# Warm-up matmuls on TensorE between the router phase and the expert phase of a gated cross-attention and mixture-of-experts kernel

A Trainium2 kernel in raw Bass, reviewed for correctness before it was run.

## The reference

~~~python
import numpy as np
import jax
import jax.numpy as jnp
def _softmax(x, axis=-1):
    return jax.nn.softmax(x, axis=axis)
def _gelu(x):
    return jax.nn.gelu(x, approximate=True)
def _silu(x):
    return jax.nn.silu(x)
def _sigmoid(x):
    return jax.nn.sigmoid(x)
def _layernorm(x, axis=-1, eps=1e-05):
    m = jnp.mean(x, axis=axis, keepdims=True)
    v = jnp.var(x, axis=axis, keepdims=True)
    return (x - m) / jnp.sqrt(v + eps)
def _scatter_add(tgt, idx, src, axis=0):
    return tgt.at[idx].add(src)
def _segment_sum(src, seg, n):
    return jax.ops.segment_sum(src, seg, n)
kernel_name = 'mk_flamingo_gated_d1_seqx_r8_79acd5'
def setup_inputs(seed: int=0):
    np.random.seed(seed)
    _w = jnp.asarray
    def _rec_inputs():
        import jax
        import jax.numpy as jnp
        _rk = jax.random.key(seed)
        x = -0.0002928 + 1 * jax.random.normal(jax.random.fold_in(_rk, 1), (2, 512, 128), jnp.float32)
        _lenS = 512 - jax.random.randint(jax.random.fold_in(_rk, 7), (2,), 0, max(1, 512 // 4) + 1, jnp.int32)
        _lenS2 = 154 - jax.random.randint(jax.random.fold_in(_rk, 8), (2,), 0, max(1, 154 // 4) + 1, jnp.int32)
        _ctx_1024P = jax.random.normal(jax.random.fold_in(_rk, 11), (2, 16, 128), jnp.float32)
        _ctx_1024c = jax.random.dirichlet(jax.random.fold_in(_rk, 511), 0.3 * jnp.ones((16,), jnp.float32), (2, 154))
        _ctx_1024t = jnp.einsum('bsk,bkd->bsd', _ctx_1024c, _ctx_1024P)
        _ctx_1024t = _ctx_1024t * jax.lax.rsqrt(jnp.mean(jnp.square(_ctx_1024t)) + 1e-12) * 0.953939
        ctx_1024 = -1.39393e-06 + 0.999914 * (_ctx_1024t + 0.3 * jax.random.normal(jax.random.fold_in(_rk, 611), (2, 154, 128), jnp.float32))
        _g = jax.random.normal(jax.random.fold_in(_rk, 9001), (2, 1), jnp.float32)
        _g = jnp.sign(_g) * jnp.maximum(jnp.abs(_g), 1.0) + (_g == 0) * 1.0
        g_xattn = _g[0]
        g_ffn = _g[1]
        return (x, ctx_1024, g_xattn, g_ffn)
    x, ctx_1024, g_xattn, g_ffn = _rec_inputs()
    def _L0_xattn_setup():
        import jax, jax.numpy as jnp
        import numpy as np
        EMBED_DIM = 128
        NUM_HEADS = 16
        HEAD_DIM = EMBED_DIM // NUM_HEADS
        key = jax.random.key(seed)
        ks = jax.random.split(key, 7)
        B, S, E = (2, 256, EMBED_DIM)
        scale = 1.0 / np.sqrt(E)
        return {'query': jax.random.normal(ks[0], (B, S, E), dtype=jnp.float32), 'key': jax.random.normal(ks[1], (B, S, E), dtype=jnp.float32), 'value': jax.random.normal(ks[2], (B, S, E), dtype=jnp.float32), 'Wq': jax.random.normal(ks[3], (E, E), dtype=jnp.float32) * scale, 'Wk': jax.random.normal(ks[4], (E, E), dtype=jnp.float32) * scale, 'Wv': jax.random.normal(ks[5], (E, E), dtype=jnp.float32) * scale, 'Wo': jax.random.normal(ks[6], (E, E), dtype=jnp.float32) * scale}
    _L0_xattn_all = _L0_xattn_setup()
    _L0_xattn_in = {k: v for k, v in _L0_xattn_all.items() if k in ('Wq', 'Wk', 'Wv', 'Wo')}
    del _L0_xattn_all
    def _L0_ffn_setup():
        import jax, jax.numpy as jnp
        import numpy as np
        DIM = 128
        N_EXPERTS = 8
        TOPK = 2
        CAPACITY_FACTOR = 1.25
        B, S = (2, 256)
        def _moe(x, Wr, W1, b1, W2, b2):
            Bsz, Sl, D = x.shape
            E = Wr.shape[1]
            T = Bsz * Sl
            capacity = max(1, int(T * CAPACITY_FACTOR / E))
            xt = x.reshape(T, D)
            probs_full = jax.nn.softmax(xt @ Wr, axis=-1)
            topv, topi = jax.lax.top_k(probs_full, TOPK)
            topv = topv / jnp.sum(topv, axis=-1, keepdims=True)
            onehot = jax.nn.one_hot(topi, E, dtype=x.dtype)
            rank = jnp.cumsum(onehot, axis=0)
            keep = (rank <= capacity).astype(x.dtype) * onehot
            w = jnp.einsum('tk,tke->te', topv, keep)
            h = jax.nn.gelu(jnp.einsum('td,edf->etf', xt, W1) + b1[:, None, :], approximate=False)
            y = jnp.einsum('etf,efd->etd', h, W2) + b2[:, None, :]
            out = jnp.einsum('te,etd->td', w, y)
            return out.reshape(Bsz, Sl, D)
        key = jax.random.key(seed)
        ks = jax.random.split(key, 6)
        D, E, F = (DIM, N_EXPERTS, 4 * DIM)
        x = jax.random.normal(ks[0], (B, S, D), dtype=jnp.float32)
        Wr = jax.random.normal(ks[1], (D, E), dtype=jnp.float32) * (1.0 / np.sqrt(D))
        W1 = jax.random.normal(ks[2], (E, D, F), dtype=jnp.float32) * (1.0 / np.sqrt(D))
        b1 = jnp.zeros((E, F), dtype=jnp.float32)
        W2 = jax.random.normal(ks[3], (E, F, D), dtype=jnp.float32) * (1.0 / np.sqrt(F))
        b2 = jnp.zeros((E, D), dtype=jnp.float32)
        return {'x': x, 'Wr': Wr, 'W1': W1, 'b1': b1, 'W2': W2, 'b2': b2}
    _L0_ffn_all = _L0_ffn_setup()
    _L0_ffn_in = {k: v for k, v in _L0_ffn_all.items() if k in ('Wr', 'W1', 'b1', 'W2', 'b2')}
    del _L0_ffn_all
    return {'x': x, 'ctx_1024': ctx_1024, 'g_xattn': g_xattn, 'g_ffn': g_ffn, 'L0_xattn_Wq': _L0_xattn_in['Wq'], 'L0_xattn_Wk': _L0_xattn_in['Wk'], 'L0_xattn_Wv': _L0_xattn_in['Wv'], 'L0_xattn_Wo': _L0_xattn_in['Wo'], 'L0_ffn_Wr': _L0_ffn_in['Wr'], 'L0_ffn_W1': _L0_ffn_in['W1'], 'L0_ffn_b1': _L0_ffn_in['b1'], 'L0_ffn_W2': _L0_ffn_in['W2'], 'L0_ffn_b2': _L0_ffn_in['b2']}
def reference(x, ctx_1024, g_xattn, g_ffn, L0_xattn_Wq, L0_xattn_Wk, L0_xattn_Wv, L0_xattn_Wo, L0_ffn_Wr, L0_ffn_W1, L0_ffn_b1, L0_ffn_W2, L0_ffn_b2):
    import jax
    import jax.numpy as jnp
    def _L0_xattn_ref(query, key, value, Wq, Wk, Wv, Wo):
        import jax, jax.numpy as jnp
        import numpy as np
        EMBED_DIM = 128
        NUM_HEADS = 16
        HEAD_DIM = EMBED_DIM // NUM_HEADS
        B, Sq, E = query.shape
        Sk = key.shape[1]
        H, D = (NUM_HEADS, HEAD_DIM)
        def split_heads(x, S):
            return x.reshape(B, S, H, D).transpose(0, 2, 1, 3)
        Q = split_heads(query @ Wq.T, Sq)
        K = split_heads(key @ Wk.T, Sk)
        V = split_heads(value @ Wv.T, Sk)
        scores = jnp.einsum('bhqd,bhkd->bhqk', Q, K) / jnp.sqrt(jnp.float32(D))
        causal = jnp.tril(jnp.ones((Sq, Sk), dtype=bool))
        scores = jnp.where(causal[None, None, :, :], scores, -jnp.inf)
        attn = jax.nn.softmax(scores, axis=-1)
        attn = jnp.nan_to_num(attn, nan=0.0)
        out = jnp.einsum('bhqk,bhkd->bhqd', attn, V)
        out = out.transpose(0, 2, 1, 3).reshape(B, Sq, E)
        return out @ Wo.T
    def _L0_ffn_ref(x, Wr, W1, b1, W2, b2):
        import jax, jax.numpy as jnp
        import numpy as np
        DIM = 128
        N_EXPERTS = 8
        TOPK = 2
        CAPACITY_FACTOR = 1.25
        B, S = (2, 256)
        def _moe(x, Wr, W1, b1, W2, b2):
            Bsz, Sl, D = x.shape
            E = Wr.shape[1]
            T = Bsz * Sl
            capacity = max(1, int(T * CAPACITY_FACTOR / E))
            xt = x.reshape(T, D)
            probs_full = jax.nn.softmax(xt @ Wr, axis=-1)
            topv, topi = jax.lax.top_k(probs_full, TOPK)
            topv = topv / jnp.sum(topv, axis=-1, keepdims=True)
            onehot = jax.nn.one_hot(topi, E, dtype=x.dtype)
            rank = jnp.cumsum(onehot, axis=0)
            keep = (rank <= capacity).astype(x.dtype) * onehot
            w = jnp.einsum('tk,tke->te', topv, keep)
            h = jax.nn.gelu(jnp.einsum('td,edf->etf', xt, W1) + b1[:, None, :], approximate=False)
            y = jnp.einsum('etf,efd->etd', h, W2) + b2[:, None, :]
            out = jnp.einsum('te,etd->td', w, y)
            return out.reshape(Bsz, Sl, D)
        return _moe(x, Wr, W1, b1, W2, b2)
    x = x + jnp.tanh(g_xattn[0]) * _L0_xattn_ref(_layernorm(x, axis=-1), ctx_1024, ctx_1024, L0_xattn_Wq, L0_xattn_Wk, L0_xattn_Wv, L0_xattn_Wo)
    x = x + jnp.tanh(g_ffn[0]) * _L0_ffn_ref(_layernorm(x, axis=-1), L0_ffn_Wr, L0_ffn_W1, L0_ffn_b1, L0_ffn_W2, L0_ffn_b2)
    return x
_drawn_inputs = setup_inputs
def setup_inputs(seed=0):
    import zlib
    import numpy as np
    out = dict(_drawn_inputs(seed))
    spreads = {'L0_ffn_b1': (0.0, 0.1), 'L0_ffn_b2': (0.0, 0.1)}
    factors = {}
    for name, (base, spread) in spreads.items():
        noise = np.random.default_rng([zlib.crc32(name.encode()), seed]).standard_normal(out[name].shape)
        drawn = base * np.exp(spread * noise) if base else spread * noise
        out[name] = jnp.asarray(drawn.astype(out[name].dtype))
    for name, factor in factors.items():
        out[name] = (out[name] * factor).astype(out[name].dtype)
    return out
~~~

## The kernel before

This version passed the check below.

Parts that the change does not touch are left out, as marked.

~~~python
from contextlib import ExitStack
import concourse.bass as bass
from concourse import mybir
F32 = mybir.dt.float32
F32R = mybir.dt.float32r
BF16 = mybir.dt.bfloat16
F16 = mybir.dt.float16
U32 = mybir.dt.uint32
ALU = mybir.AluOpType
ACT = mybir.ActivationFunctionType
AX = mybir.AxisListType
P = 128
B, S, D = 2, 512, 128
C = 154
H, HD = 16, 8
T = B * S
NT = T // P
QT = S // P
C1 = C - P
CP = P + 32
Q1 = S - P
E, F = 8, 512
FC = F // P
TOPK = 2
CAP = max(1, int(T * 1.25 / E))
SLOTS = TOPK * CAP
ST = -(-SLOTS // P)
LAST = SLOTS - (ST - 1) * P
ROW = 132
SCALE = float(HD) ** -0.5
NEG = -1e30
EPS = 1e-5
FAR = 8192.0
OW = HD + 1
NG = 4 * B
VW = 32
SPLIT_FIRST = 4
PRODUCTS = ((0, 0), (0, 1), (1, 0))
def groups_of_heads(qt):
    if qt == 0:
        return [(4 * n, 4, P) for n in range(4)]
    return [(0, 3, C), (3, 3, C), (6, 3, C), (9, 3, C), (12, 2, C), (14, 2, C)]
def build(nc, x, ctxT, gx, gf, wqT, wkT, wvT, woT, wr, w1, b1T, w2, b2T, out):
    with ExitStack() as stack:
        def sb(name, shape, dt=F32):
            return stack.enter_context(nc.sbuf_tensor(name, shape, dt))
        def psum(name, shape, dt=F32):
            return stack.enter_context(nc.psum_tensor(name, shape, dt))
        def sem(name):
            return stack.enter_context(nc.semaphore(name))
        slots = nc.dram_tensor("slots", (E * SLOTS, ROW), F32, kind="Internal").ap()
        results = nc.dram_tensor("results", (TOPK * T, D), F32, kind="Internal").ap()
        X = sb("X", [P, NT, D])
        CT = sb("CT", [P, B, P + 4 * 32])
        WQ, WK, WV, WO = (sb(n, [P, D]) for n in ("WQ", "WK", "WV", "WO"))
        WR = sb("WR", [P, E])
        W1 = sb("W1", [P, 2, F])
        B1 = sb("B1", [P, E, FC])
        W2 = sb("W2", [P, 2, FC, D])
        B2 = sb("B2", [P, E])
        G = sb("G", [P, 2])
        zeros = sb("zeros", [P, D])
        slot0 = sb("slot0", [P, ROW])
        identf = sb("identf", [P, P])
        identb = sb("identb", [P, P], BF16)
        identr = sb("identr", [P, P], F32R)
        head_mask = sb("head_mask", [P, 4, 4])
        block_mask = sb("block_mask", [P, 4])
        minus_raw = sb("minus_raw", [P, 4, 2])
        minus_one = sb("minus_one", [P, 1])
        pack_q = sb("pack_q", [P, 2, 4, 4, 4, HD], F32R)
        mask_q = sb("mask_q", [P, 4, P], BF16)
        mask_k0 = sb("mask_k0", [P, P], BF16)
        mask_k1 = sb("mask_k1", [P, 32], BF16)
        fold = sb("fold", [P, 4, OW])
        upto = sb("upto", [P, P], BF16)
        ones = sb("ones", [P, P], BF16)
        expert_no = sb("expert_no", [P, E])
        base = sb("base", [P, TOPK, E])
        choice_row = sb("choice_row", [P, ST])
        half = sb("half", [P, NT])
        stats = sb("stats", [P, NT, 6])
        mean_var = sb("mean_var", [P, NT, 2])
        rstd = sb("rstd", [P, NT])
        xn_all = sb("xn_all", [P, 2 * NT * D])
        xn = xn_all[:, 0:NT * D].rearrange("p (n d) -> p n d", n=NT)
        xnT = xn_all[:, NT * D:2 * NT * D].rearrange("p (b q) -> p b q", b=B)
        q_all = sb("q_all", [P, 2 * B * S], F32R)
        qT = q_all[:, :].rearrange("p (w b q) -> p w b q", w=2, b=B)
        kT = sb("kT", [P, B, CP])
        kT_part = sb("kT_part", [P, 2, B, CP], F32R)
        shared = sb("shared", [P, B * H * C + B * 4 * P], F32R)
        kTr = shared[:, 0:B * H * C].rearrange("p (b h k) -> p b h k", b=B, h=H)
        q_pack_all = sb("q_pack_all", [P, 4 * B * S], F32R)
        q_pack = q_pack_all[:, :].rearrange("p (i b q) -> p i b q", i=4, b=B)
        pack_k = q_pack_all[:, 0:2 * 4 * P].rearrange("p (w i j s d) -> p w i j s d", w=2, i=4, j=4, s=4)
        w1_all = sb("w1_all", [P, E * 2 * F], F32R)
        k_pack = w1_all[:, SPLIT_FIRST * 2 * F:SPLIT_FIRST * 2 * F + 4 * B * CP].rearrange(
            "p (i b k) -> p i b k", i=4, b=B)
        k1 = shared[:, B * H * C:B * H * C + B * 4 * P].rearrange("p (b i j k) -> p b i j k", b=B, i=4, j=4)
        v0 = sb("v0", [P, B, H, VW])
        v1 = sb("v1", [P, B, 4, 4, VW])
        top = sb("top", [P, QT, H, 4 * HD], F32R)
        p0_all = sb("p0_all", [P, 2 * 4 * S])
        p0 = p0_all[:, :].rearrange("p (t j q) -> p t j q", t=2, j=4)
        p1 = sb("p1", [P, 2, Q1])
        parts_all = sb("parts_all", [P, 2 * 2 * 4 * S], F16)
        pack_raw = parts_all[:, 0:2 * 2 * 2 * 4 * P].bitcast(F32).rearrange(
            "p (k w i j s d) -> p k w i j s d", k=2, w=2, i=4, j=4, s=4)
        w_late = p0_all[:, :].rearrange("p (e w f) -> p e w f", e=E - SPLIT_FIRST, w=2)
        oT = sb("oT", [P, 2, S])
        inv = sb("inv", [P, NG, QT, 4])
        attn = sb("attn", [P, QT, 4, 4, HD])
        attnT = CT[:, :, :].rearrange("p b k -> p (b k)")
        gate = sb("gate", [P, 2])
        x1 = X
        rows = sb("rows", [P, NT, ROW])
        rowsT = sb("rowsT", [P, S])
        logits = sb("logits", [P, NT, E])
        best = sb("best", [P, NT, E])
        best_at = sb("best_at", [P, NT, E], U32)
        chosen = sb("chosen", [P, NT, TOPK])
        onehot = sb("onehot", [P, NT, TOPK, E], BF16)
        diff = sb("diff", [P, NT])
        ediff = sb("ediff", [P, NT])
        weight = sb("weight", [P, NT, TOPK])
        picked = sb("picked", [P, NT * TOPK, E])
        rank = sb("rank", [P, NT * TOPK])
        first = sb("first", [P, NT * TOPK])
        over = sb("over", [P, NT * TOPK])
        slot_of = sb("slot_of", [P, NT * TOPK], U32)
        xs = parts_all[:, 0:2 * E * ST * ROW].bitcast(F32).rearrange("p (e n r) -> p e n r", e=E, n=ST)
        xsT = q_all[:, 0:2 * 2 * SLOTS].rearrange("p (t w s) -> p t w s", t=2, w=2)
        hT = p0_all[:, 0:2 * FC * SLOTS].rearrange("p (t c s) -> p t c s", t=2, c=FC)
        hT_part = shared[:, 0:2 * 2 * FC * SLOTS].rearrange("p (t w c s) -> p t w c s", t=2, w=2, c=FC)
        w1_part = w1_all[:, :].rearrange("p (e w f) -> p e w f", e=E, w=2)
        w2_low = sb("w2_low", [P, SPLIT_FIRST, 2, FC, D], F32R)
        w2_high = q_pack_all[:, 0:(E - SPLIT_FIRST) * 2 * FC * D].rearrange(
            "p (e w c d) -> p e w c d", e=E - SPLIT_FIRST, w=2, c=FC)
        def w1_whole(e):
            return W1[:, e % 2] if e < SPLIT_FIRST else w_late[:, e - SPLIT_FIRST, 0]
        def w2_whole(e):
            return W2[:, e % 2] if e < SPLIT_FIRST else w_late[:, e - SPLIT_FIRST, 1].rearrange(
                "p (c d) -> p c d", c=FC)
        def w2_part(e):
            return w2_low[:, e] if e < SPLIT_FIRST else w2_high[:, e - SPLIT_FIRST]
        y = p1[:, :, :].rearrange("p t (n d) -> p t n d", d=D)
        gelu_first = sb("gelu_first", [P, 1])
        yT = sb("yT", [P, 2, ST * P])
        result_of = sb("result_of", [P, E, ST], U32)
        yk = xn_all[:, :].rearrange("p (n k d) -> p n k d", k=TOPK, n=NT)
        fin = X
        sc = psum("sc", [P, 4, 512])
        sc1 = psum("sc1", [P, 512])
        av = psum("av", [P, 512])
        turn = [psum(f"turn{n}", [P, 512]) for n in range(2)]
        x_in = [sem(f"x_in{b}") for b in range(B)]
        ctx_in, ctx_rep, wk_in, wv_in, wq_in, wo_in, small_in = (
            sem(n) for n in ("ctx_in", "ctx_rep", "wk_in", "wv_in", "wq_in", "wo_in", "small_in"))
        w_in = [sem(f"w_in{e}") for e in range(E)]
        pool_step = sem("pool_step")
        zero_ready = sem("zero_ready")
        consts1, consts2, consts3 = sem("consts1"), sem("consts2"), sem("consts3")
        laid = sem("laid")
        vec_step = sem("vec_step")
        var_ready, rstd_ready, xn_ready = sem("var_ready"), sem("rstd_ready"), sem("xn_ready")
        kv_ps, kT_ready, v_ready = (sem(n) for n in ("kv_ps", "kT_ready", "v_ready"))
        minus_ready, k_packed_ps, k_packed = sem("minus_ready"), sem("k_packed_ps"), sem("k_packed")
        q_packed_ps, q_packed = sem("q_packed_ps"), sem("q_packed")
        kT_split, kTr_first, kTr_ready, k_ready = sem("kT_split"), sem("kTr_first"), sem("kTr_ready"), sem("k_ready")
        xnT_ps, xnT_ready, q_ps, q_high, q_ready = (
            sem(n) for n in ("xnT_ps", "xnT_ready", "q_ps", "q_high", "q_ready"))
        turn_full, turn_free = sem("turn_full"), sem("turn_free")
        pack_raw_ready, pack_ready = sem("pack_raw_ready"), sem("pack_ready")
        sc_full, sc_free, pv_done = sem("sc_full"), sem("sc_free"), sem("pv_done")
        oT_ready = sem("oT_ready")
        w_high, w_split, w_late_split = sem("w_high"), sem("w_split"), sem("w_late_split")
        fold_made = sem("fold_made")
        cleared = sem("cleared")
# ... lines 180 to 182 left out
        diff_ready, ediff_ready = sem("diff_ready"), sem("ediff_ready")
        sent = sem("sent")
        xs_in = [sem(f"xs_in{e}") for e in range(E)]
        xsT_high = sem("xsT_high")
# ... lines 187 to 198 left out
        LATER = [(1, 0), (2, 0), (1, 1), (2, 1), (1, 2), (2, 2), (1, 3), (1, 4), (2, 3), (2, 4)]
        NPIECES = 4
        BESIDE = [(6, 0, 1), (7, 0, 2)]
        BEHIND = [(5, 0, 0), (7, 0, 3), (8, 0, 4)]
# ... lines 203 to 206 left out
        FIRST_HEADS = 6
# ... lines 208 to 211 left out
        turns = shares[0] * ["maximum"] + [("pack", 0)]
        for g in range(NG + 2):
            turns += ["maximum" for n in range(3) for _ in maxima_beside(g, n)]
            turns += [("fold", g - 2)] if g >= 2 else []
            turns += ["maximum" for _ in maxima_beside(g, 3)]
            turns += ["after" for when, _, _ in BESIDE if when == g]
            turns += [("pack", g + 1)] if g + 1 < NG else []
            turns += ["after" for when, _, _ in BEHIND if when == g]
        def fold_use(g):
# ... lines 221 to 223 left out
        def _(sp):
# ... lines 225 to 240 left out
            for e in range(E):
                if 2 <= e < SPLIT_FIRST:
                    sp.wait_ge(w_split, e - 1)
                if e == SPLIT_FIRST:
                    sp.wait_ge(pv_done, NG)
                sp.dma_start(w1_whole(e), w1[e]).then_inc(w_in[e], 16)
                sp.dma_start(w2_whole(e), w2[e].rearrange("(c p) d -> p c d", p=P)).then_inc(w_in[e], 16)
            sp.wait_ge(sent, 16 * NT * TOPK)
            for e in range(E):
                full = slots[e * SLOTS:e * SLOTS + (ST - 1) * P, :].rearrange("(n p) r -> p n r", p=P)
# ... lines 251 to 264 left out
        def _(pool):
# ... lines 266 to 293 left out
            def root(tiles, n):
                pool.wait_ge(var_ready, n)
                nc.gpsimd.tensor_tensor(rstd[:, slice(*tiles)], mean_var[:, slice(*tiles), 1],
                                        half[:, slice(*tiles)], ALU.pow).then_inc(rstd_ready, 1)
            step(pool.memset(mask_q[:, :, :], 0.0))
            pool.affine_select(out=mask_q[:, :, :], in_=mask_q[:, :, :], compare_op=ALU.is_ge, fill=NEG,
                               base=0, pattern=[[0, 4], [-1, P]], channel_multiplier=1)
            pool.tensor_copy(identr[:, :], identf[:, :])
            pool.tensor_copy(identb[:, :], identf[:, :]).then_inc(consts2, 1)
            root((0, QT), 1)
            pool.wait_ge(ctx_in, 32)
# ... lines 305 to 349 left out
            pool.iota(expert_no[:, :], pattern=[[1, E]], base=0, channel_multiplier=0,
                      allow_small_or_imprecise_dtypes=True)
            pool.iota(base[:, :, :], pattern=[[CAP, TOPK], [SLOTS, E]], base=-1, channel_multiplier=0,
                      allow_small_or_imprecise_dtypes=True)
            pool.memset(rows[:, :, D:ROW], 0.0)
            pool.memset(choice_row[:, 0:1], 0.0)
            step(pool.memset(choice_row[:, 1:ST], 1.0))
            step(pool.memset(choice_row[0:CAP - P, 1:2], 0.0))
            pool.iota(rows[:, :, D], pattern=[[TOPK * P, NT]], base=0, channel_multiplier=TOPK,
                      allow_small_or_imprecise_dtypes=True).then_inc(consts3, 1)
            def split_weights(n):
                e = n // 2
# ... lines 362 to 372 left out
            for k, (t0, t1) in enumerate(blocks):
                pool.wait_ge(slot_ready, k + 1)
                for c in range(TOPK * t0, TOPK * t1):
# ... lines 376 to 378 left out
                    nc.gpsimd.indirect_dma_start(
                        out=slots, out_offset=bass.IndirectOffsetOnAxis(ap=slot_of[:, c:c + 1], axis=0),
                        in_=rows[:, c // TOPK, :], in_offset=None,
                        bounds_check=E * SLOTS - 1, oob_is_err=False).then_inc(sent, 16)
            pool.wait_ge(result_rows, 2)
            for e in range(E):
# ... lines 385 to 392 left out
        def _(act):
# ... lines 394 to 397 left out
            def turned_rows(b):
                act.wait_ge(xnT_ps, b + 1)
                act.activation(xnT[:, b, :], sc[:, b, :], ACT.Copy).then_inc(xnT_ready, 1)
            def high_queries(b):
                act.wait_ge(q_ps, b + 1)
                act.activation(qT[:, 0, b, :], sc[:, 2 + b, :], ACT.Copy).then_inc(q_high, 1)
            def packing(n):
                act.wait_ge(pack_raw_ready, n + 1)
# ... lines 406 to 440 left out
            def copy_values(g):
# ... lines 442 to 444 left out
                act.activation(oT[:, g % 2, :], av[:, :], ACT.Copy).then_inc(oT_ready, 1)
            for g in range(NG):
                t = g % 2
                if g >= 2:
                    act.wait_ge(pv_done, g - 1)
                for pair in range(2):
                    heads = slice(2 * pair, 2 * pair + 2)
                    act.wait_ge(sc_full, 3 * g + pair + 1)
                    act.activation(p0[:, t, heads, :], sc[:, heads, :], ACT.Exp,
                                   scale=SCALE).then_inc(sc_free, 1)
                if g + 1 < NG:
                    pack(g + 1)
                act.wait_ge(sc_full, 3 * g + 3)
                act.activation(p1[:, t, :], sc1[:, 0:Q1], ACT.Exp, scale=SCALE).then_inc(sc_free, 1)
                if g >= 1:
                    copy_values(g - 1)
            copy_values(NG - 1)
            for e in range(SPLIT_FIRST, E):
                high_weights(e)
# ... lines 464 to 480 left out
            for e in range(E):
# ... lines 482 to 487 left out
                for c in range(FC):
                    act.wait_ge(h_ps, FC * e + c + 1)
                    act.activation(hT[:, e % 2, c, :], sc[:, c, 0:SLOTS], ACT.Gelu,
                                   bias=B1[:, e, c:c + 1]).then_inc(h_ready, 1)
                if e:
# ... lines 493 to 502 left out
        def _(pe):
# ... lines 504 to 516 left out
            pe.wait_ge(wk_in, 16)
            pe.matmul(sc1[:, 0:B * CP], WK[:, :], CT[:, :, 0:CP], start=True, stop=True).then_inc(kv_ps, 1)
            def queries(b):
                pe.wait_ge(xnT_ready, b + 1)
                pe.matmul(sc[:, 2 + b, :], WQ[:, :], xnT[:, b, :], start=True, stop=True).then_inc(q_ps, 1)
            def turn_rows(b):
                pe.wait_ge(xn_ready, b + 1)
                for t in range(QT):
                    mm = pe.transpose(sc[:, b, t * P:t * P + P], xn[:, QT * b + t, :], identf[:, :])
                mm.then_inc(xnT_ps, 1)
            pe.wait_ge(wq_in, 16)
# ... lines 528 to 542 left out
            def maxima(todo):
                for b, qt, h0, nh, keys in todo:
# ... lines 545 to 549 left out
                    mm = pe.matmul(o, qT[:, 0, b, qt * P:qt * P + P], kTr[:, b, h0:h0 + nh, 0:keys],
                                   start=True, stop=(qt >= 2), skip_group_check=True)
                    if qt == 0:
                        mm = pe.matmul(o, identb[:, :], mask_q[:, 0:nh, :], start=False, stop=True,
                                       skip_group_check=True)
                    if qt == 1:
                        mm = pe.matmul(o[:, :, P:C], identb[:, :], mask_q[:, 0:nh, 0:C1], start=False,
                                       stop=True, skip_group_check=True)
                    mm.then_inc(turn_full, 1)
            def pack_dims(b, i, ps):
                for part in range(2):
                    pe.matmul(ps, pack_q[:, part, i].rearrange("p j s d -> p (j s d)"), qT[:, part, b, :],
                              start=(part == 0), stop=False, skip_group_check=True)
            def pack_maxima(i, ps):
                for t in range(QT):
                    mm = pe.matmul(ps[:, t * P:t * P + P],
                                   top[:, t, 4 * i:4 * i + 4, :].rearrange("p j s -> p (j s)"), identr[:, :],
                                   start=False, stop=True, skip_group_check=True)
                return mm
            def scores(g, pair):
                b, i = divmod(g, 4)
                pe.wait_ge(q_packed, g + 1)
                if g:
                    pe.wait_ge(sc_free, 3 * g - 2 + pair)
                heads = (2 * pair, 2 * pair + 1)
                for j in heads:
                    q = slice(32 * j, 32 * j + 32)
                    pe.matmul(sc[:, j, :], k_pack[q, i, b, 0:P], q_pack[q, i, b, :], start=True, stop=False,
                              skip_group_check=True)
                for j in heads:
                    mm = pe.matmul(sc[:, j, 0:P], identb[:, :], mask_k0[:, :], start=False, stop=True,
                                   skip_group_check=True)
                mm.then_inc(sc_full, 1)
            def last_scores(g):
                b, i = divmod(g, 4)
                if g:
                    pe.wait_ge(sc_free, 3 * g)
                pe.matmul(sc1[:, 0:Q1], k1[:, b, i].rearrange("p j k -> p (j k)"), q_pack[:, i, b, P:S],
                          start=True, stop=False, skip_group_check=True)
                pe.matmul(sc1[:, 0:32], identb[:, :], mask_k1[:, :], start=False, stop=True,
                          skip_group_check=True).then_inc(sc_full, 1)
            def values(g):
                b, i = divmod(g, 4)
                if g:
                    pe.wait_ge(oT_ready, g)
                pe.wait_ge(sc_free, 3 * g + 3)
                for j in range(4):
                    pe.matmul(av[32 * j:32 * j + VW, :], v0[:, b, 4 * j + i, :], p0[:, g % 2, j, :],
                              start=True, stop=False, skip_group_check=True)
                pe.matmul(av[:, P:S], v1[:, b, i].rearrange("p j d -> p (j d)"), p1[:, g % 2, :],
                          start=False, stop=True, skip_group_check=True).then_inc(pv_done, 1)
            def fold_parts(g):
                pe.wait_ge(oT_ready, g + 1)
# ... lines 603 to 605 left out
                for t in range(QT):
                    mm = pe.matmul(ps[:, t * w:t * w + w], oT[:, g % 2, t * P:t * P + P],
                                   fold[:, :, :].rearrange("p j d -> p (j d)"), start=(t == 0), stop=True,
                                   skip_group_check=True)
                mm.then_inc(turn_full, 1)
                use_of["fold", g] = full[0]
            def post(k, n):
# ... lines 613 to 620 left out
                if n == 1:
# ... lines 622 to 624 left out
                    for c, t in zip(here, tiles):
                        q = t % QT * P
                        mm = pe.matmul(ps[:, c * D:c * D + D], attnT[:, q:q + P], WO[:, :],
                                       start=(c == 0), stop=True, skip_group_check=True)
                if n == 2:
                    pe.wait_ge(rows_ready, k + 1)
# ... lines 631 to 633 left out
                if n == 3:
# ... lines 635 to 637 left out
                    for c, t in zip(here, tiles):
                        q = t % QT * P
                        mm = pe.matmul(ps[:, c * E:c * E + E], rowsT[:, q:q + P], WR[:, :],
                                       start=(c == 0), stop=True, skip_group_check=True)
                if n == 4:
                    pe.wait_ge(onehot_ready, k + 1)
# ... lines 644 to 646 left out
                    for c, t in zip(here, tiles):
                        for u in range(t + 1):
                            mm = pe.matmul(ps[:, c * w:c * w + w], ones[:, :] if u < t else upto[:, :],
                                           onehot[:, u].rearrange("p k e -> p (k e)"),
                                           start=(c == 0 and u == 0), stop=(u == t), skip_group_check=True)
                mm.then_inc(turn_full, 1)
                use_of[n, k] = full[0]
# ... lines 654 to 656 left out
                pack_dims(b, i, ps[:, :])
                pe.wait_ge(turn_free, use_of["maxima", g])
                pack_maxima(i, ps).then_inc(q_packed_ps, 1)
            def project_values():
                pe.wait_ge(wv_in, 16)
                pe.wait_ge(ctx_rep, B)
                pe.wait_ge(k_packed, 4)
                for b in range(B):
                    pe.matmul(av[:, b * D:b * D + D], CT[:, b, 0:P], WV[:, :], start=(b == 0), stop=True,
                              skip_group_check=True)
                for b in range(B):
                    mm = pe.matmul(av[:, (B + b) * D:(B + b) * D + D], CT[:, b, P:P + 128], WV[:, :],
                                   start=False, stop=True, skip_group_check=True)
                mm.then_inc(kv_ps, 1)
            turn_rows(1)
            pe.wait_ge(consts2, 1)
            pe.wait_ge(kTr_first, 1)
            pe.wait_ge(q_high, 1)
            maxima(maxima_first[:3])
            project_values()
            maxima(maxima_first[3:])
            queries(1)
            pe.wait_ge(pack_ready, 2)
            pe.wait_ge(q_ready, 1)
            pack(0)
            pe.wait_ge(k_ready, 1)
            pe.wait_ge(consts3, 1)
            pe.wait_ge(q_ready, 2)
            for g in range(NG + 2):
                if g == 0:
                    pe.wait_ge(kTr_ready, 1)
                if g == 2:
                    pe.wait_ge(kTr_ready, 2)
                maxima(maxima_beside(g, 0))
                if g < NG:
                    scores(g, 0)
                maxima(maxima_beside(g, 1))
                if g < NG:
                    scores(g, 1)
                maxima(maxima_beside(g, 2))
                if g < NG:
                    last_scores(g)
                if g >= 2:
                    fold_parts(g - 2)
                maxima(maxima_beside(g, 3))
                for when, k, n in BESIDE:
                    if when == g:
                        post(k, n)
                if g == 1:
                    pe.wait_ge(v_ready, 5)
                if 1 <= g <= NG:
                    values(g - 1)
                if g + 1 < NG:
                    pack(g + 1)
                if g == 3:
                    pe.wait_ge(k_ready, 2)
                for when, k, n in BEHIND:
                    if when == g:
                        post(k, n)
            for k, n in LATER:
                post(k, n)
            def gather(e):
                ps = turn[e % 2]
                pe.wait_ge(xs_in[e], 32)
                if e == 0:
                    pe.wait_ge(turn_free, full[0])
                if e > 1:
                    pe.wait_ge(xsT_ready, e - 1)
                for n in range(ST):
                    m = P if n < ST - 1 else LAST
                    mm = pe.transpose(ps[:, n * P:n * P + m], xs[0:m, e, n, 0:D], identf[0:m, 0:m])
                mm.then_inc(xsT_ps, 1)
            def up(e):
                if e < SPLIT_FIRST:
                    pe.wait_ge(w_split, e + 1)
                else:
                    pe.wait_ge(w_late_split, e - SPLIT_FIRST + 1)
                pe.wait_ge(xsT_ready, e + 1)
                if e == 0:
                    pe.wait_ge(sc_free, 3 * NG)
                for c in range(FC):
                    if e:
                        pe.wait_ge(h_ready, FC * (e - 1) + c + 1)
                    for wp, xp in PRODUCTS:
                        mm = pe.matmul(sc[:, c, 0:SLOTS], w1_part[:, e, wp, c * P:c * P + P],
                                       xsT[:, e % 2, xp, :], start=(wp == xp == 0), stop=(wp == 1))
                    mm.then_inc(h_ps, 1)
            def down(e):
                ps = (sc1, av)[e % 2][:, 0:SLOTS]
                if e >= 2:
                    pe.wait_ge(y_ready, e - 1)
                for c in range(FC):
                    if c % 2 == 0:
                        pe.wait_ge(h_split, 2 * e + c // 2 + 1)
                    for wp, hp in PRODUCTS:
                        mm = pe.matmul(ps, w2_part(e)[:, wp, c, :], hT_part[:, e % 2, hp, c, :],
                                       start=(c == 0 and wp == hp == 0), stop=(c == FC - 1 and wp == 1))
                mm.then_inc(yT_ps, 1)
            def turn_results(e):
                pe.wait_ge(yT_ready, e + 1)
                pe.wait_ge(padded, 1)
                for n in range(ST):
                    mm = pe.transpose((sc1, av)[e % 2][:, n * P:n * P + P], yT[:, e % 2, n * P:n * P + P],
                                      identf[:, :])
                mm.then_inc(y_ps, 1)
            gather(0)
            for e in range(E):
                if e + 1 < E:
                    gather(e + 1)
                up(e)
                if e >= 2:
                    turn_results(e - 2)
                if e:
                    down(e - 1)
            turn_results(E - 2)
            down(E - 1)
            turn_results(E - 1)
        @block.vector
        def _(dve):
            steps, uses, banks, norms = [0], [0], [0], [0]
            def step(ins):
                steps[0] += 1
                ins.then_inc(vec_step, 1)
                dve.wait_ge(vec_step, steps[0])
            def bank():
                uses[0] += 1
                dve.wait_ge(turn_full, uses[0])
                banks[0] += 1
                return turn[(banks[0] - 1) % 2]
            def pass_bank():
                banks[0] += 1
            def statistics(tiles, src):
                for t in range(*tiles):
                    last = dve.bn_stats(stats[:, t, :], src[:, t, :])
                step(last)
                for t in range(*tiles):
                    last = dve.bn_aggr(mean_var[:, t, :], stats[:, t, :])
                step(last)
                v = mean_var[:, slice(*tiles), 1]
                dve.tensor_scalar(v, v, EPS, None, ALU.add).then_inc(var_ready, 1)
            def layernorm(tiles, src, dst, ready):
                norms[0] += 1
                dve.wait_ge(rstd_ready, norms[0])
                for t in range(*tiles):
                    last = dve.tensor_scalar(dst[:, t, 0:D], src[:, t, :], mean_var[:, t, 0:1],
                                             rstd[:, t:t + 1], ALU.subtract, ALU.mult)
                last.then_inc(ready, 1)
            def maxima(todo):
                for b, qt, h0, nh, keys in todo:
                    ps = bank()
                    dve.tensor_reduce(top[:, qt, h0:h0 + nh, 3 * HD],
                                      ps[:, 0:nh * keys].rearrange("p (h k) -> p h k", h=nh),
                                      AX.X, ALU.max).then_inc(turn_free, 1)
            def normalise(g):
                ps = bank()[:, 0:QT * 4 * OW].rearrange("p (t j d) -> p t j d", t=QT, j=4)
                step(dve.reciprocal(inv[:, g], ps[:, :, :, HD]))
                dve.tensor_tensor(attn[:, :, g % 4], ps[:, :, :, 0:HD],
                                  inv[:, g].unsqueeze(3).to_broadcast([P, QT, 4, HD]),
                                  ALU.mult).then_inc(turn_free, 1)
            def copy_turned(dst, k):
                t0, t1 = blocks[k]
                ps = bank()
                dve.tensor_copy(dst[:, t0 % QT * P:t0 % QT * P + (t1 - t0) * P],
                                ps[:, 0:(t1 - t0) * P]).then_inc(turn_free, 1)
            def residual(k):
                tiles = slice(*blocks[k])
                ps = bank()
                dve.wait_ge(gate_ready, 1)
                dve.scalar_tensor_tensor(x1[:, tiles, :].rearrange("p t d -> p (t d)"),
                                         ps[:, 0:(tiles.stop - tiles.start) * D], gate[:, 0:1],
                                         X[:, tiles, :].rearrange("p t d -> p (t d)"),
                                         ALU.mult, ALU.add).then_inc(turn_free, 1)
                dve.wait_ge(turn_free, uses[0])
                statistics(blocks[k], x1)
            def choose(k):
                t0, t1 = blocks[k]
                n = t1 - t0
                cols = slice(TOPK * t0, TOPK * t1)
                ps = bank()
                dve.tensor_copy(logits[:, t0:t1, :].rearrange("p t e -> p (t e)"),
                                ps[:, 0:n * E]).then_inc(turn_free, 1)
                dve.wait_ge(turn_free, uses[0])
                for t in range(t0, t1):
                    last = dve.max(best[:, t, :], logits[:, t, :])
                step(last)
                for t in range(t0, t1):
                    last = dve.max_index(best_at[:, t, :], best[:, t, :], logits[:, t, :])
                step(last)
                step(dve.tensor_copy(chosen[:, t0:t1, :], best_at[:, t0:t1, 0:TOPK]))
                dve.wait_ge(consts3, 2)
                oh = onehot[:, t0:t1].rearrange("p t k e -> p (t k) e")
                dve.tensor_tensor(oh, expert_no[:, :].unsqueeze(1).to_broadcast([P, n * TOPK, E]),
                                  chosen[:, t0:t1, :].rearrange("p t k -> p (t k)").unsqueeze(2)
                                  .to_broadcast([P, n * TOPK, E]), ALU.is_equal).then_inc(onehot_ready, 1)
                dve.tensor_tensor(diff[:, t0:t1], best[:, t0:t1, 1], best[:, t0:t1, 0],
                                  ALU.subtract).then_inc(diff_ready, 1)
                dve.wait_ge(onehot_ready, k + 1)
                step(dve.tensor_tensor(picked[:, cols, :].rearrange("p (t k) e -> p t (k e)", k=TOPK),
                                       oh.rearrange("p (t k) e -> p t (k e)", k=TOPK),
                                       base[:, :, :].rearrange("p k e -> p (k e)").unsqueeze(1)
                                       .to_broadcast([P, n, TOPK * E]), ALU.mult))
                step(dve.tensor_reduce(first[:, cols], picked[:, cols, :], AX.X, ALU.add))
            def place(k):
                t0, t1 = blocks[k]
                cols = slice(TOPK * t0, TOPK * t1)
                ps = bank()
                dve.tensor_tensor(picked[:, cols, :],
                                  ps[:, 0:(t1 - t0) * TOPK * E].rearrange("p (c e) -> p c e", e=E),
                                  onehot[:, t0:t1].rearrange("p t k e -> p (t k) e"),
                                  ALU.mult).then_inc(turn_free, 1)
                dve.wait_ge(turn_free, uses[0])
# ... lines 868 to 891 left out
            def low_queries(b):
                dve.wait_ge(q_high, b + 1)
                dve.tensor_tensor(qT[:, 1, b, :], sc[:, 2 + b, :], qT[:, 0, b, :],
                                  ALU.subtract).then_inc(q_ready, 1)
            low_queries(0)
# ... lines 897 to 900 left out
            def after(k, n):
# ... lines 902 to 909 left out
                if n == 4:
                    place(k)
            for g in range(NG + 2):
                for n in range(3):
                    maxima(maxima_beside(g, n))
                if g >= 2:
                    normalise(g - 2)
                if g + 1 < NG:
                    maxima(maxima_beside(g, 3))
                for when, k, n in BESIDE:
                    if when == g:
                        after(k, n)
                if g + 1 < NG:
                    pass_bank()
                if (g, 0, 1) in BESIDE:
# ... lines 925 to 993 left out
def kernel(x, ctx_1024, g_xattn, g_ffn, L0_xattn_Wq, L0_xattn_Wk, L0_xattn_Wv, L0_xattn_Wo,
# ... lines 995 to 1016 left out
    for name, a in arrays.items():
        arrays[name] = a = np.ascontiguousarray(a)
        args.append(nc.dram_tensor(name, a.shape, mybir.dt.from_np(a.dtype), kind="ExternalInput").ap())
    out = nc.dram_tensor("out", (T, D), F32, kind="ExternalOutput").ap()
# ... lines 1021 to 1024 left out
~~~

## The change

TensorE has nothing to do between the last router piece and the first expert's rows, because those rows must be scattered to DRAM and loaded back. The change fills the end of that gap with 18 identity matmuls over a 512-column view of `mask_q`, so that the PE clock is warm when the expert matmuls start. They write the four `sc` banks, which are free once the attention scores have been consumed and which `up(0)` restarts. A wait on `sent` holds them back until twelve of the sixteen scatters have landed, so that the burst sits close to the expert phase.

~~~diff
--- before.py
+++ after.py
@@ -34,8 +34,10 @@
 OW = HD + 1
 NG = 4 * B
 VW = 32
 SPLIT_FIRST = 4
+WARM = 18
+WARM_AFTER = 12
 PRODUCTS = ((0, 0), (0, 1), (1, 0))
 def groups_of_heads(qt):
     if qt == 0:
         return [(4 * n, 4, P) for n in range(4)]
@@ -70,8 +72,9 @@
         minus_one = sb("minus_one", [P, 1])
         pack_q = sb("pack_q", [P, 2, 4, 4, 4, HD], F32R)
         mask_q = sb("mask_q", [P, 4, P], BF16)
         mask_k0 = sb("mask_k0", [P, P], BF16)
+        upto_wide = mask_q[:, :, :].rearrange("p h k -> p (h k)")
         mask_k1 = sb("mask_k1", [P, 32], BF16)
         fold = sb("fold", [P, 4, OW])
         upto = sb("upto", [P, P], BF16)
         ones = sb("ones", [P, P], BF16)
@@ -758,8 +761,13 @@
                 for n in range(ST):
                     mm = pe.transpose((sc1, av)[e % 2][:, n * P:n * P + P], yT[:, e % 2, n * P:n * P + P],
                                       identf[:, :])
                 mm.then_inc(y_ps, 1)
+            pe.wait_ge(sc_free, 3 * NG)
+            pe.wait_ge(sent, 16 * WARM_AFTER)
+            for n in range(WARM):
+                pe.matmul(sc[:, n % 4, :], identb[:, :], upto_wide[:, :], start=True, stop=True,
+                          skip_group_check=True)
             gather(0)
             for e in range(E):
                 if e + 1 < E:
                     gather(e + 1)
~~~

## The check

The check is the build for the chip, then a run in the instruction-level simulator with its race detector on. The run must end, and the outputs must be finite and agree with the reference within bounds. The ways it can end:

A. it passes
B. a data race: two accesses to the same memory (SBUF, PSUM or DRAM) that nothing orders, a PSUM bank conflict among them
C. a semaphore race: a wait that different increments can meet, or an increment or clear that is not ordered with a wait and can change what the wait sees
D. deadlock or hang: instructions wait on each other for ever, whether the build finds the cycle, the simulator stops, or the run times out
E. NaN or inf turns up in an output or on the way
F. wrong values: finite, but they differ from the reference by more than the check allows
G. a read of memory that was never written or still holds another tile's data, or an access out of bounds
H. the build refuses the kernel: no space, an operand or instruction that the hardware rules do not allow, or a check of the builder such as low-precision accumulation
I. the chip stops the program with an error

## The review, before the run

**Operands.** `upto_wide` is a view of `mask_q`, `[P, 4, P]` BF16 flattened to 512 columns. Pool writes `mask_q` before `consts2`, and TensorE passed `pe.wait_ge(consts2, 1)` before its first maxima. `mask_q` and `identb` have their own allocations, and no visible later line writes either. Safe.

**Shapes and numerics.** The stationary operand is 128×128 bf16. The moving operand is 128×512 bf16, and the output is 512 fp32, exactly one bank. `maxima` already uses the same pair of operands. Values are 0 or about -1e30, multiplied by 0 or 1, so every product and sum is finite. Nothing reads the result.

**PSUM `sc`.** ACT's Exp reads it during attention. Each group gives three `sc_free` increments, two for the pairs and one for `sc1`, all from ACT in order. `3 * NG` = 24 is the final value, so every Exp has finished. The earlier readers of `sc` (`turned_rows`, `high_queries`, `low_queries`) were ordered before `scores(0)` by the `q_ready` waits. The router pieces go through `turn`, as DVE's `bank()` shows. `up(0)` later writes `sc[:, c, 0:SLOTS]` with `start=True` on the same in-order engine. ACT's Gelu reads only after `h_ps`. No bank conflict, and no stale accumulation.

**Deadlock.** The new wait needs twelve scatters. Those need `slot_ready`, hence `place` for the early blocks, hence `post(k, 4)`, all of which TensorE issues before this point. `gather(0)` already waited on `xs_in[0]`, which SP loads only after `sp.wait_ge(sent, 16 * NT * TOPK)`. The new wait is weaker than that, so no cycle appears.

**Semaphore `sent`.** This is the place that deserves the least trust. Pool issues `NT * TOPK` = 16 indirect DMAs, each with `.then_inc(sent, 16)`, for a final value of 256. The old wait on SP asked for all 256, which only the full set of increments can meet. The new line `pe.wait_ge(sent, 16 * WARM_AFTER)` asks for 192, a value in the middle of the stream.

The schedule suggests three blocks, with block 0 as the first batch and blocks 1 and 2 sharing the second. If blocks 1 and 2 are two tiles each, columns 0–11 belong to the first two blocks and 12–15 to the last. Before the last four, Pool waits only on `slot_ready`, which comes from DVE's `place` and not from the completion of earlier scatters. TensorE's wait does not hold back Pool either.

All sixteen DMAs can therefore be in flight on one semaphore. Then 192 can be met by the first twelve scatters, or by some of the last four together with parts of earlier ones. The Trainium skill's page "DMA: Bandwidth & Descriptors" says that engines finish independently, that an intermediate value does not tell which bytes have landed, and that each in-flight slot needs its own semaphore.

No data depends on this wait; it only sets the time of the burst. Wrong values are therefore not the risk, but a detector that judges the wait itself has an ambiguous one to report. The rest of the kernel avoids this form: `x_in` has one semaphore per batch, and `w_in` and `xs_in` one per expert. Each visible wait on them asks for the full count of its DMAs.

Two things could still save it. The omitted lines just before `indirect_dma_start` might wait for earlier scatters, or the detector might treat one Pool queue as completing in order. Nothing visible supports either.

**Build.** No new allocation is made, and the operands and the matmul form are already in use. Safe.

Chances: A 0.31, B 0.03, C 0.60, D 0.02, E 0.01, F 0.01, G 0.01, H 0.01, I 0.00.

Forecast: C

## The result

The version failed with a semaphore race.

~~~text
SemaphoreRace: PE (I-1247) waits for semaphore $163 sent >= 192, which can be met by Pool (I-277) (incremented it to 16), Pool (I-280) (incremented it to 32), Pool (I-283) (incremented it to 48), Pool (I-286) (incremented it to 64), Pool (I-289) (incremented it to 80), Pool (I-296) (incremented it to 96), Pool (I-299) (incremented it to 112), Pool (I-302) (incremented it to 128), Pool (I-306) (incremented it to 144), Pool (I-309) (incremented it to 160), Pool (I-312) (incremented it to 176), Pool (I-315) (incremented it to 192) and also by Pool (I-289) (incremented it to 80), Pool (I-296) (incremented it to 96), Pool (I-299) (incremented it to 112), Pool (I-302) (incremented it to 128), Pool (I-306) (incremented it to 144), Pool (I-309) (incremented it to 160), Pool (I-312) (incremented it to 176), Pool (I-315) (incremented it to 192), Pool (I-319) (incremented it to 208), Pool (I-322) (incremented it to 224), Pool (I-325) (incremented it to 240), Pool (I-328) (incremented it to 256): on hardware the wait may pass after either.
~~~

## The repair

A later version passed the same check. Against the failing version:

~~~diff
--- before.py
+++ after.py
@@ -29,20 +29,19 @@
 ROW = 132
 SCALE = float(HD) ** -0.5
 NEG = -1e30
 EPS = 1e-5
 FAR = 8192.0
 OW = HD + 1
 NG = 4 * B
 VW = 32
 SPLIT_FIRST = 4
-WARM = 18
-WARM_AFTER = 12
+WARM = 14
 PRODUCTS = ((0, 0), (0, 1), (1, 0))
 def groups_of_heads(qt):
     if qt == 0:
         return [(4 * n, 4, P) for n in range(4)]
     return [(0, 3, C), (3, 3, C), (6, 3, C), (9, 3, C), (12, 2, C), (14, 2, C)]
 def build(nc, x, ctxT, gx, gf, wqT, wkT, wvT, woT, wr, w1, b1T, w2, b2T, out):
     with ExitStack() as stack:
         def sb(name, shape, dt=F32):
             return stack.enter_context(nc.sbuf_tensor(name, shape, dt))
@@ -757,19 +756,19 @@
                 mm.then_inc(yT_ps, 1)
             def turn_results(e):
                 pe.wait_ge(yT_ready, e + 1)
                 pe.wait_ge(padded, 1)
                 for n in range(ST):
                     mm = pe.transpose((sc1, av)[e % 2][:, n * P:n * P + P], yT[:, e % 2, n * P:n * P + P],
                                       identf[:, :])
                 mm.then_inc(y_ps, 1)
             pe.wait_ge(sc_free, 3 * NG)
-            pe.wait_ge(sent, 16 * WARM_AFTER)
+            pe.wait_ge(w_late_split, E - SPLIT_FIRST)
             for n in range(WARM):
                 pe.matmul(sc[:, n % 4, :], identb[:, :], upto_wide[:, :], start=True, stop=True,
                           skip_group_check=True)
             gather(0)
             for e in range(E):
                 if e + 1 < E:
                     gather(e + 1)
                 up(e)
                 if e >= 2:
~~~

## Which parts matter

Each of these was run through the same check:

- only the part of the repair at lines 766 to 766 (from `pe.wait_ge(sent, 16 * WARM_AFTER)`) of the failing version: passed the check

## Why

**The fault.** The change adds one line that asks for a middle value of a shared DMA semaphore:

`pe.wait_ge(sent, 16 * WARM_AFTER)`

With `WARM_AFTER = 12` this is a wait for 192. All the increments of `sent` come from Pool's scatter loop, where each `nc.gpsimd.indirect_dma_start` ends in `.then_inc(sent, 16)`. With B = 2 and S = 512, T is 1024, so NT = 8 and `NT * TOPK` = 16. The final value is 16 × 16 = 256.

**The arithmetic of the message.** Counted in full increments, 192 is twelve out of sixteen. The tool lists two such sets. The first is the twelve earliest scatters, Pool I-277 to I-315. The second leaves out the first four (I-277, I-280, I-283, I-286). It takes the eight from I-289 to I-315 and the last four, I-319, I-322, I-325 and I-328, which again makes 12 × 16 = 192.

The second set is possible only if the last four scatters can complete before the first four have. Nothing printed prevents that. Pool goes from one scatter to the next in program order, but the increment comes when the DMA completes, and the visible waits around the loop are on `slot_ready`, not on earlier scatters. The new wait stands on TensorE and does not hold Pool back. Lines 376 to 378 are left out of the listing, but the message itself shows that the detector found no ordering there that settles the matter.

**Why the older wait on `sent` was accepted.** SP waits with `sp.wait_ge(sent, 16 * NT * TOPK)`, which is 256. That needs all sixteen increments, so only one set can meet it. That line was in the earlier passing version and is not named in the message.

**The repair.** The line that removes the fault is

`pe.wait_ge(w_late_split, E - SPLIT_FIRST)`

in place of the wait on `sent`. The run of that line alone passed, so it suffices. TensorE no longer waits on `sent` anywhere shown. The new wait asks `w_late_split` for 4. This is a value TensorE already waited for in the passing version: `up(7)` waits for `e - SPLIT_FIRST + 1` = 4. The increments of `w_late_split` lie in lines left out; the passing run shows that the detector accepts the earlier wait.

The change of `WARM` from 18 to 14 and the removal of `WARM_AFTER` have nothing to do with the result. With line 766 alone, `WARM` stays at 18 and `WARM_AFTER` stays defined but unused, and that passed.

**Cure or silence.** The ambiguous wait is gone, so the race is removed rather than hidden. The wait was never needed for data: the banks `sc` are made safe by `pe.wait_ge(sc_free, 3 * NG)`, and the scattered rows are protected by SP's wait for 256 and by `xs_in`. What the repair changes is the event that times the burst, from scatter progress to the splitting of the late weights.

**Not settled.** No timing is shown, so neither version is shown to warm the PE clock at the right moment. A wait for the full 256 on TensorE should also have only one meaning, but would start the burst later; not run. Dropping the second wait and keeping `sc_free` only was also not run.

## On a chip

The ambiguity is real on a chip: the Trainium skill's page "DMA: Bandwidth & Descriptors" says that DMAs in flight on one semaphore can fill each other's counts, so that a middle value does not tell which have landed. In this kernel the code shows no damage from it, since the burst reads only constants and writes `sc` banks guarded by `sc_free`. At most the start of the warm-up would stand for a different set of finished scatters, which rests on reading the code and not on a chip run.

## The review in hindsight

The forecast of C was right, and for the reason the tool gives. The deciding step set the two waits on `sent` side by side: 256, "which only the full set of increments can meet", against 192, "a value in the middle of the stream". It then asked whether the last four scatters could count towards 192 before the first ones were done, and found no visible wait that stopped them. The tool's second set is that case: the first four left out, the last four in.

The review also kept two questions apart. It said that no data depended on the wait, so wrong values were not the risk, and still judged the wait by itself. Its sketch of how the blocks divide the columns was marked as a supposition, and the argument does not need it: the visible wait before each block is on `slot_ready`, however the columns are divided. No real flaw shows in the argument.

## What to carry to other kernels

When a change adds a wait on a DMA semaphore that already exists, count all the increments that can be in flight at that point and ask whether a different subset adds up to the same value. With several DMAs outstanding on one semaphore and nothing to order them, a value below the full total of those that can be in flight may be met in more than one way, and the check reported that here as a semaphore race although no data depends on it. A wait used only to time something is checked like any other, so hang it on an event that can be met in one way only, such as the full total of a semaphore, and check that none of its increments depends on work that the waiting engine does only after the wait.
